# A change to a kernel

A Trainium2 kernel in raw Bass. Each change is traced through the code before it is run; then its result is given, and at the end why.

## The inputs

From the reference program:

~~~python
kernel_name = 'mk_decoder_postln_d4_seqx_r8_7cb74f'
~~~

The reference program's inputs, by name, type and shape:

~~~text
x: float32 [4, 256, 128]
ctx_768: float32 [4, 1601, 96]
mask_BxS2_bf1: bool [4, 1601]
L0_attn_WQ: float32 [128, 128]
L0_attn_WK: float32 [128, 128]
L0_attn_WV: float32 [128, 128]
L0_xattn_Wq: float32 [128, 128]
L0_xattn_Wk: float32 [96, 128]
L0_xattn_Wv: float32 [96, 128]
L0_xattn_Wo: float32 [128, 128]
L0_ffn_Ws1: float32 [128, 64]
L0_ffn_Ws2: float32 [64, 128]
L0_ffn_W1: float32 [8, 128, 64]
L0_ffn_W2: float32 [8, 64, 128]
L0_ffn_Wr: float32 [128, 8]
L1_attn_Wq: float32 [128, 128]
L1_attn_Wk: float32 [128, 128]
L1_attn_Wv: float32 [128, 128]
L1_attn_g_scale: float32 []
L1_xattn_Wq: float32 [128, 128]
L1_xattn_bq: float32 [128]
L1_xattn_Wk: float32 [96, 128]
L1_xattn_bk: float32 [128]
L1_xattn_Wv: float32 [96, 128]
L1_xattn_bv: float32 [128]
L1_ffn_router_prob: float32 [4, 256, 4]
L1_ffn_norm_w: float32 [128]
L1_ffn_norm_b: float32 [128]
L1_ffn_q_w: float32 [128, 128]
L1_ffn_q_b: float32 [128]
L1_ffn_k_w: float32 [128, 128]
L1_ffn_k_b: float32 [128]
L1_ffn_v_w: float32 [128, 128]
L1_ffn_v_b: float32 [128]
L1_ffn_o_w: float32 [128, 128]
L1_ffn_o_b: float32 [128]
L2_attn_Wq: float32 [128, 128]
L2_attn_Wk: float32 [128, 128]
L2_attn_Wv: float32 [128, 128]
L2_attn_Wo: float32 [128, 128]
L2_attn_bo: float32 [128]
L2_attn_gamma: float32 [128]
L2_attn_beta: float32 [128]
L2_xattn_Wq: float32 [128, 128]
L2_xattn_bq: float32 [128]
L2_xattn_Wk: float32 [96, 128]
L2_xattn_bk: float32 [128]
L2_xattn_Wv: float32 [96, 128]
L2_xattn_bv: float32 [128]
L2_xattn_W1: float32 [128, 256]
L2_xattn_b1: float32 [256]
L2_xattn_W2: float32 [256, 128]
L2_xattn_b2: float32 [128]
L2_ffn_gate_w: float32 [8, 128]
L2_ffn_gate_b: float32 [8]
L2_ffn_up_w: float32 [8, 408, 128]
L2_ffn_up_b: float32 [8, 408]
L2_ffn_gp_w: float32 [8, 408, 128]
L2_ffn_gp_b: float32 [8, 408]
L2_ffn_down_w: float32 [8, 128, 408]
L2_ffn_down_b: float32 [8, 128]
L3_attn_in_proj_w: float32 [4, 384, 128]
L3_attn_in_proj_b: float32 [4, 384]
L3_attn_out_proj_w: float32 [4, 128, 128]
L3_attn_out_proj_b: float32 [4, 128]
L3_attn_ffn1_w: float32 [4, 512, 128]
L3_attn_ffn1_b: float32 [4, 512]
L3_attn_ffn2_w: float32 [4, 128, 512]
L3_attn_ffn2_b: float32 [4, 128]
L3_attn_ln1_w: float32 [4, 128]
L3_attn_ln1_b: float32 [4, 128]
L3_attn_ln2_w: float32 [4, 128]
L3_attn_ln2_b: float32 [4, 128]
L3_attn_final_w: float32 [128]
L3_attn_final_b: float32 [128]
L3_xattn_Wq: float32 [128, 1024]
L3_xattn_Wk: float32 [96, 1024]
L3_xattn_Wv: float32 [96, 1024]
L3_xattn_Wo: float32 [1024, 128]
L3_xattn_bo: float32 [128]
L3_ffn_weight_q: int8 [128, 128]
L3_ffn_weight_scale: float32 [128]
L3_ffn_bias: float32 [128]
~~~

## The kernel

This version passes the check below. Parts that the changes do not touch are left out, as marked.

~~~python
from contextlib import ExitStack
import numpy as np
import concourse.bass as bass
from concourse import mybir
F32 = mybir.dt.float32
F32R = mybir.dt.float32r
BF16 = mybir.dt.bfloat16
I8 = mybir.dt.int8
U8 = mybir.dt.uint8
I32 = mybir.dt.int32
ALU = mybir.AluOpType
ACT = mybir.ActivationFunctionType
AX = mybir.AxisListType
NB, T, D = 4, 256, 128
NKEY, CD = 1601, 96
CR = CD + 2
NKT = 13
# ... lines 18 to 21 left out
CH = [0, 400, 800, 1199]
CHN = 402
KT0 = [128 * k for k in range(12)] + [NKEY - 128]
NLAYER = 15
# ... lines 26 to 28 left out
def layer_columns():
    lay = []
    def add(**kw):
        off, got = 0, {}
        for k, n in kw.items():
            got[k] = (off, n)
            off += n
        got["_n"] = off
        lay.append(got)
    add(q=128, k=128, v=128, band=512)
    add(q=512, k=512, v=128, o=128, qv=4, lo=2, tail=1, seln=512, seld=512)
    add(s1=64, w1=512, s2=128, w2=512, r=8, idx=16)
    add(q=512, k=512, v=128, kv=4, lo=2, bl=128, g=1, seln=512, seld=512)
    add(q=128, k=128, v=128, qb=1)
    add(q=512, k=512, v=128, o=128, qv=4, kv=4, lo=2, nw=1, nb=1, mt=256, mr=256, vb=128, ob=128, seln=256, seld=256)
    add(q=128, k=128, v=128, o=128, bo=128, ga=128, be=128)
    add(q=512, k=512, v=128, qv=4, lo=2, tail=1, w1=256, b1=2, w2=256, b2=128, seln=512, seld=512)
    add(gp=NE * FE, up=NE * FE, dn=NE * 4 * 128, gb=32, ub=32, gw=8, gwb=8, idx=16)
# ... lines 47 to 53 stand in the diff
SLOT_COLS = [max(LAY[i]["_n"] for i in range(p, NLAYER, 2)) for p in range(2)]
class Later:
    def matmul(self, *a, **k):
        return "matmul", a, k
    def transpose(self, *a, **k):
        return "transpose", a, k
    def activation(self, *a, **k):
        return "activation", a, k
    def copy(self, *a, **k):
        return "copy", a, k
    def tensor_copy(self, *a, **k):
        return "tensor_copy", a, k
    def tensor_scalar(self, *a, **k):
        return "tensor_scalar", a, k
    def tensor_tensor(self, *a, **k):
        return "tensor_tensor", a, k
    def scalar_tensor_tensor(self, *a, **k):
        return "scalar_tensor_tensor", a, k
    def tensor_reduce(self, *a, **k):
        return "tensor_reduce", a, k
    def reciprocal(self, *a, **k):
        return "reciprocal", a, k
# ... lines 76 to 79 left out
    def memset(self, *a, **k):
        return "memset", a, k
    def dma_start(self, *a, **k):
        return "dma_start", a, k
LATER = Later()
WAIT = "wait"
# ... lines 86 to 90 left out
def cost(eng, call):
    name, a, k = call
    n = columns(a[0])
    if eng == "pe":
        passes = 4 if a[2].dtype == F32 else 1
        rows = a[0].shape[0]
        side = 4 if rows <= 32 else 2 if rows <= 64 else 1
        return max(64, n) * passes / side / 2400.0
    if eng == "act":
        return 0.2 + n / 1400.0
    if eng == "dve":
        return 0.07 + max(n, columns(a[1]) if name == "tensor_reduce" else 0) / 960.0
    if eng == "pool":
# ... lines 104 to 111 stand in the diff
        self.q = {e: [] for e in ("pe", "act", "dve", "pool", "sp")}
        self.n = {e: 0 for e in self.q}
        self.seen = {e: {} for e in self.q}
        self.dma = 0
        self.idle = {e: 0.0 for e in self.q}
        self.done = {}
        self.start = 0.0
    def put(self, eng, fn, waits, inc=True):
        call, need, at = fn(LATER), {}, self.idle[eng]
        def walk(w):
            at = 0.0
            for x in w:
                if isinstance(x, list):
                    at = max(at, walk(x))
                elif x is not None:
                    at = max(at, self.done[x])
                    if self.seen[eng].get(x[0], 0) < x[1]:
                        need[x[0]] = max(need.get(x[0], 0), x[1])
            return at
        self.start = max(at, walk(list(waits)) + 0.06)
        self.seen[eng].update(need)
        end = self.start + cost(eng, call)
        self.idle[eng] = self.start + 0.05 if eng == "sp" else end
        token = None
        if inc == "dma":
            token, self.dma = (f"d{self.dma}", 16), self.dma + 1
        elif inc:
            k = self.n[eng]
            self.n[eng] += 1
            token = (f"{eng}{k // self.PER}", k % self.PER + 1)
        if token:
            self.done[token] = end
        self.q[eng].append((need, call, token and token[0], 16 if inc == "dma" else 1))
        return token
class Pool:
    def __init__(self, tiles):
        self.free = [(t, []) for t in tiles]
    def take(self):
        return self.free.pop(0)
    def give(self, tile, tokens):
        self.free.append((tile, list(tokens)))
class Stream:
    pass
def decoder(nc, A, out, stop=NLAYER, dbg=None):
    Q = Queues()
    procs = []
    def pe(fn, *w, inc=True):
        return Q.put("pe", fn, w, inc)
    def act(fn, *w):
        return Q.put("act", fn, w)
    def dve(fn, *w):
        return Q.put("dve", fn, w)
    def pool(fn, *w):
        return Q.put("pool", fn, w)
    def dma(fn, *w):
        return Q.put("sp", fn, w, "dma")
    with ExitStack() as ctx:
        def sb(name, cols, dt=F32, rows=128):
            return ctx.enter_context(nc.sbuf_tensor(name, [rows, cols], dt))
        def ps(name, cols):
            return ctx.enter_context(nc.psum_tensor(name, [128, cols], F32))
# ... lines 173 to 175 left out
        P2, PM, PA = Pool(ps2), Pool(psm), Pool([psa])
        wslot = [sb("wslot0", SLOT_COLS[0]), sb("wslot1", SLOT_COLS[1])]
        X = sb("X", NB * T)
        XO = sb("XO", NB * T)
        cst = sb("cst", 128 + 1)
        ident = cst[:, 0:128]
        neg_half = cst[:, 128:129]
        ones_row = sb("ones_row", 128, rows=1)
        bone = sb("bone", 256)
        identr = sb("identr", 128, F32R)
        cmr = [sb(f"cmr{i}", 384, F32R) for i in range(1)]
        wqb = sb("wqb", 128, BF16)
        wqi = sb("wqi", 32, I32)
        identb = sb("identb", 128, BF16)
        streams = []
        for i in range(2):
            S = Stream()
            S.i = i
# ... lines 194 to 200 stand in the diff
            S.xT = sb(f"xT{i}", T)
            S.z = sb(f"z{i}", T)
            S.xb = sb(f"xb{i}", T)
            S.sm = sb(f"sm{i}", 192)
            S.hb = ctx.enter_context(nc.sbuf_tensor(f"hb{i}", [128, 512], BF16))
            S.war = []
            S.ctx_free = []
            S.batches = [2 * i, 2 * i + 1]
            streams.append(S)
        t_cst = dma(lambda e: e.dma_start(cst[:, :], A["cst"]))
# ... lines 211 to 213 left out
        w_tok = [None] * NLAYER
        ended = [[] for _ in range(NLAYER)]
        def load_weights(L, waits):
            n = LAY[L]["_n"]
            w_tok[L] = dma(lambda e: e.dma_start(wslot[L % 2][:, 0:n], A[f"w{L}"]), waits)
        load_weights(0, [])
        load_weights(1, [])
        t_ones = pool(lambda e: e.memset(ones_row[:, :], 1.0))
# ... lines 222 to 227 left out
        t_id = [t_cst, t_idr, t_idb]
        def W(L, name, rows=128):
            o, n = LAY[L][name]
            return wslot[L % 2][0:rows, o:o + n]
        def xrow(b):
            return X[:, b * T:(b + 1) * T]
        def v2(ap):
            return ap.rearrange("p (t d) -> p t d", t=2)
        def bank():
            while not PM.free:
                yield WAIT
            return PM.take()
        def ln(S, z, dst, eps, w):
            st = S.sm[:, 0:12]
            mv = S.sm[:, 12:16]
            rs = S.sm[:, 16:18]
# ... lines 244 to 250 left out
        def turn(S, src, dst, w, scale=None, bias=None, wb=None):
# ... lines 252 to 261 left out
        def rows_out(S, lhs, rhs, w):
            m, free = yield from bank()
            n = len(lhs)
            for i in range(2):
                for k in range(n):
                    t = pe(lambda e, i=i, k=k: e.matmul(m[:, 128 * i:128 * i + 128], lhs[k][:, 128 * i:128 * i + 128],
                                                        rhs[k], start=(k == 0), stop=(k == n - 1)),
                           w, free, inc=(i == 1 and k == n - 1))
            return m, t
        def residual(S, b, m, t, base, wb):
# ... lines 272 to 280 stand in the diff
        def heads(S, b, L, d, src, srcw, cross, cw, c=C8, causal=False, norm=False):
            R, _ = slots(d)
            G, H = 128 // R, 128 // d
            NG, NQ = H // G, H // 4
            E1 = d + 1
            nkt = NKT if cross else 2
            Vv = S.V[:, 0:nkt * H * E1].rearrange("p (k h e) -> p k h e", k=nkt, h=H)
            PT = S.PT
            O = PT[:, 0:256 * NQ].rearrange("p (q n) -> p q n", q=NQ)
            On, rden = PT[:, 1024:1280], PT[:, 1280:1536]
            tq, hq = PT[:, 1536:1792], PT[:, 1792:2048]
# ... lines 292 to 340 stand in the diff
                                              stop=True), wt, free)
                    return m, t
                def split(name, vec, dst, lo, w):
                    m, t = yield from project(name, vec, T)
                    if norm:
                        a = act(lambda e: e.copy(tq, m[:, 0:T]), t, w)
                        s = act(lambda e: e.activation(hq, m[:, 0:T], ACT.Square), t, w)
                        PM.give(m, [a, s])
                        m2, free = yield from bank()
# ... lines 350 to 358 left out
                            t = dve(lambda e: e.tensor_scalar(tq, tq, W(L, "kv")[:, g:g + 1], None, ALU.add), t)
# ... lines 360 to 364 left out
                    else:
                        t = dve(lambda e: e.tensor_scalar(tq, m[:, 0:T], W(L, vec)[:, g:g + 1], None, ALU.add), t, w)
                        PM.give(m, [t])
                    h = dve(lambda e: e.tensor_copy(hq.bitcast(F32R), tq), t)
                    return h
                if cross:
                    kt_ = []
                    for ci, s0 in enumerate(CH):
                        m, free = yield from bank()
                        t = pe(lambda e, m=m, s0=s0: e.matmul(m[:, 0:CHN], W(L, "k", CR)[:, 128 * g:128 * g + 128],
                                                              S.ctx[0:CR, s0:s0 + CHN], start=True, stop=True), wt, free)
# ... lines 376 to 397 stand in the diff
                    if cross:
                        for qt in range(2):
                            for ci, s0 in enumerate(CH):
                                m, free = yield from bank()
                                t = pe(lambda e, m=m, r=r, qt=qt, s0=s0: e.matmul(
                                    m[:, 0:CHN], qbd[:, r, 128 * qt:128 * qt + 128], ks[:, s0:s0 + CHN], start=True,
# ... lines 404 to 410 stand in the diff
                    else:
                        m, free = yield from bank()
                        for qt in range(2):
                            t = pe(lambda e, m=m, r=r, qt=qt: e.matmul(
                                m[:, 256 * qt:256 * qt + 256], qbd[:, r, 128 * qt:128 * qt + 128], ks[:, 0:T], start=True,
                                stop=not causal), q_tok, k_tok, free)
                            if causal and qt == 0:
                                t = pe(lambda e, m=m: e.matmul(m[:, 0:256], identr[:, :], S.cm[:, 0:256], start=False,
                                                               stop=True), S.cm_tok, t_id)
                            elif causal:
                                t = pe(lambda e, m=m: e.matmul(m[:, 384:512], identr[:, :], S.cm[:, 0:128], start=False,
# ... lines 422 to 428 stand in the diff
                if cross:
                    mx = [dve(lambda e: e.tensor_reduce(
                        Mx[:, :, 0:128:R].rearrange("p t r -> p r t"),
                        part[:, 0:8 * G].rearrange("p (r t c) -> p r t c", r=G, t=2), AX.X, ALU.max, negate=True), mx)]
# ... lines 433 to 439 stand in the diff
                        mt.append(act(lambda e, r=r: e.copy(qbd[R * r:R * r + 1, r, :], m[R * r:R * r + 1, 0:T]), t))
                    else:
# ... lines 442 to 447 stand in the diff
                        yield WAIT
                    av, avw = PA.take()
                def weigh(k, Pb, pt):
                    part_q = causal and k == 1
                    for r in range(G):
                        h = g * G + r
                        o = 32 * (h % 4)
                        dst = av[o:o + E1, 128:256] if part_q else av[o:o + E1, 0:256]
                        rhs = Pb[:, 256 * r + 128:256 * r + 256] if part_q else Pb[:, 256 * r:256 * r + 256]
                        t = pe(lambda e, h=h, k=k, dst=dst, rhs=rhs: e.matmul(
                            dst, Vv[:, k, h, :], rhs, start=(k == 0), stop=(k == nkt - 1)), pt, vt, avw,
                            inc=(r == G - 1))
                    return t
                todo = None
                for k in range(nkt):
# ... lines 463 to 465 left out
                    s0 = KT0[k] if cross else 128 * k
# ... lines 467 to 481 left out
                    Pb = S.P[:, 1024 * (pn % 2):1024 * (pn % 2) + 256 * G]
                    if half:
                        so = s[:, 0:256 * G].rearrange("p (r n) -> p r n", r=G)[:, :, 128:256]
                        po = Pb.rearrange("p (r n) -> p r n", r=G)[:, :, 128:256]
                    else:
                        so, po = s[:, 0:256 * G], Pb
                    a = act(lambda e, so=so, po=po: e.activation(po, so, ACT.Exp, scale=c), t, p_free[pn % 2])
                    P2.give(s, [a])
                    yield
                    if todo:
                        p_free[todo[3]] = [weigh(*todo[:3])]
                    todo = (k, Pb, a, pn % 2)
                    pn += 1
# ... lines 495 to 507 stand in the diff
                    t = pe(lambda e, name=name, c0=c0, q=q: e.matmul(
                        m[:, c0:c0 + 256], W(L, name)[:, 128 * q:128 * q + 128], O[:, q, :], start=(q == 0),
                        stop=(q == NQ - 1)), o_tok, free)
            a = dve(lambda e: e.reciprocal(rden, m[:, 256:512]), t)
            a = dve(lambda e: e.tensor_tensor(On, m[:, 0:256], rden, ALU.mult), a)
            PM.give(m, [a])
            S.war = [last, a, t]
            return On, a
        def base_plus(S, b, bias, w):
            return pool(lambda e: e.tensor_tensor(v2(S.xb[:, :]), v2(xrow(b)),
                                                  bias.unsqueeze(1).to_broadcast([128, 2, 128]), ALU.add), w)
        def l0_attn(S, b, L, xw):
            tx = yield from turn(S, xrow(b), S.xT[:, :], [xw, S.war])
            wt = [w_tok[L], tx]
            q, k = S.PT[:, 0:256], S.PT[:, 256:512]
            vv = S.PT[:, 512:768]
            Sc, Pr, PT = S.PT[:, 768:1280], S.PT[:, 1280:1792], S.PT[:, 1792:2304]
# ... lines 525 to 544 left out
            ex = [act(lambda e, i=i: e.activation(Pr[:, 256 * i:256 * i + 256], Sc[:, 256 * i:256 * i + 256], ACT.Exp,
                                                  bias=nm_[:, i:i + 1], accum_out=sm_[:, i:i + 1]), a, S.war)
# ... lines 547 to 564 left out
        def l0_xattn(S, b, L, xw):
            cw = load_ctx(S, b)
            tx = yield from turn(S, xrow(b), S.xT[:, :], [xw, S.war])
# ... lines 568 to 703 left out
        def row_values(S, L, name, c0, V, wt, war):
            vt = []
            for k0 in range(0, NKT, 4):
                n = min(4, NKT - k0)
                m, free = yield from bank()
                rows = 128
                for k in range(n):
                    s0 = 128 * (k0 + k)
                    rows = min(128, NKEY - s0)
                    t = pe(lambda e, m=m, k=k, s0=s0, rows=rows: e.matmul(
                        m[0:rows, 128 * k:128 * k + 128], S.ctx[0:CR, s0:s0 + rows], W(L, name, CR)[:, c0:c0 + 128],
                        start=True, stop=True), wt, free)
                t = act(lambda e, m=m, k0=k0, n=n, rows=rows: e.copy(
                    V[0:rows, k0:k0 + n, :], m[0:rows, 0:128 * n].rearrange("p (k n) -> p k n", k=n)), t, war)
                PM.give(m, [t])
                vt.append(t)
                yield
            return vt
# ... lines 722 to 777 left out
            tx = dve(lambda e: e.tensor_tensor(S.xT[:, :], S.xT[:, :], W(L, "mt"), ALU.mult), tx)
            On, t = yield from heads(S, b, L, 16, S.xT[:, :], tx, False, None, c=float(128 ** -0.5))
            t = dve(lambda e: e.tensor_tensor(On, On, W(L, "mt"), ALU.mult), t)
# ... lines 781 to 871 left out
        def l2_ffn(S, b, L, xw):
# ... lines 873 to 953 left out
            pt, acc = yield from down(*pend)
            S.war = [pt, acc]
            return ln(S, S.z[:, :], xrow(b), LN_EPS, acc)
        def l3_attn(S, b, L, xw):
            first, last = L == 9, L == 12
# ... lines 959 to 969 left out
            tx = yield from turn(S, S.z[:, :], S.xT[:, :], [nrm, S.war], scale=W(L, "l1w"), bias=W(L, "l1b"), wb=w_tok[L])
            On, t = yield from heads(S, b, L, 8, S.xT[:, :], tx, False, None, causal=True)
            bp = base_plus(S, b, W(L, "ob"), [xw, w_tok[L], S.war])
            m, t = yield from rows_out(S, [On], [W(L, "o")], t)
            S.war = S.war + [t]
            x1 = dve(lambda e, m=m: e.tensor_tensor(xrow(b), m[:, 0:T], S.xb[:, :], ALU.add), t, bp, S.keep[b])
            PM.give(m, [x1])
            nrm = ln(S, xrow(b), S.z[:, :], LN_EPS, [x1, tx])
            bp = base_plus(S, b, W(L, "f2b"), [x1])
            yield
            tx = yield from turn(S, S.z[:, :], S.xT[:, :], [nrm, S.war], scale=W(L, "l2w"), bias=W(L, "l2b"))
# ... lines 981 to 1000 left out
            x2 = dve(lambda e, m=m: e.tensor_tensor(xrow(b), m[:, 0:T], S.xb[:, :], ALU.add), t, bp, nrm)
            PM.give(m, [x2])
            if not last:
                return [x2]
            yield
            a = ln(S, xrow(b), S.z[:, :], LN_EPS, [x2, tx])
            a = dve(lambda e: e.tensor_tensor(v2(S.z[:, :]), v2(S.z[:, :]),
                                              W(L, "fw").unsqueeze(1).to_broadcast([128, 2, 128]), ALU.mult), a)
            a = dve(lambda e: e.tensor_tensor(v2(S.z[:, :]), v2(S.z[:, :]),
                                              W(L, "fb").unsqueeze(1).to_broadcast([128, 2, 128]), ALU.add), a)
# ... lines 1011 to 1104 stand in the diff
            s = S.sm
            am, sc, ri = s[:, 26:28], s[:, 28:30], s[:, 30:32]
            magic = 12582912.0
            a = dve(lambda e: e.tensor_reduce(am, v2(xrow(b)), AX.X, ALU.max, apply_absolute_value=True), xw, S.war)
            a = dve(lambda e: e.tensor_scalar(sc, am, 1e-6, 1.0 / 127.0, ALU.max, ALU.mult), a)
            a = dve(lambda e: e.reciprocal(ri, sc), a)
            qz = S.PT[:, 0:256]
            t = [dve(lambda e, i=i: e.tensor_scalar(v2(qz)[:, i, :], v2(xrow(b))[:, i, :], ri[:, i:i + 1], magic, ALU.mult,
                                                    ALU.add), a, S.war) for i in range(2)]
            t = dve(lambda e: e.tensor_scalar(qz, qz, magic, 127.0, ALU.subtract, ALU.min), t)
            qb, qT = S.hb[:, 0:256], S.hb[:, 256:512]
# ... lines 1116 to 1119 left out
            for i in range(2):
                t = pe(lambda e, i=i: e.transpose(mb[:, 128 * i:128 * i + 128], qb[:, 128 * i:128 * i + 128],
                                                  identb[:, :]), t, free, t_id)
            t = act(lambda e: e.copy(qT, mb), t)
            PM.give(m, [t])
            bp = base_plus(S, b, W(L, "bi"), [xw, w_tok[L], S.war])
            m, t = yield from rows_out(S, [qT], [wqb[:, :]], [t, t_wqb])
            a = [dve(lambda e, i=i, m=m: e.scalar_tensor_tensor(
                v2(S.z[:, :])[:, i, :], m[:, 128 * i:128 * i + 128], sc[:, i:i + 1], W(L, "ws"), ALU.mult, ALU.mult), t,
                w_tok[L]) for i in range(2)]
            PM.give(m, a)
            a = dve(lambda e: e.tensor_tensor(S.z[:, :], S.z[:, :], S.xb[:, :], ALU.add), a, bp)
# ... lines 1132 to 1141 stand in the diff
        def run(S):
            xw = {b: [x_ready[b]] for b in S.batches}
            for L in range(stop):
                while w_tok[L] is None:
                    yield WAIT
                for b in S.batches:
                    xw[b] = yield from LAYERS[L](S, b, L, xw[b])
                    yield
                ended[L].append([S.war, list(xw.values())])
# ... lines 1151 to 1155 left out
        for S in streams:
            procs.append(Proc(run(S)))
        while procs:
            ready = [p for p in procs if not p.held]
# ... lines 1160 to 1170 left out
        for e in Q.q:
            for need, call, name, k in Q.q[e]:
                if name and name not in sems:
                    sems[name] = ctx.enter_context(nc.semaphore("s_" + name))
# ... lines 1175 to 1188 left out
        def _(eng):
            play(eng, "pe", {"matmul": eng.matmul, "transpose": eng.transpose})
        @block.scalar
        def _(eng):
            play(eng, "act", {"activation": eng.activation, "copy": eng.copy})
        @block.vector
        def _(eng):
# ... lines 1196 to 1198 left out
        def _(eng):
            play(eng, "pool", lanes(eng))
        @block.sync
        def _(eng):
            play(eng, "sp", {"dma_start": eng.dma_start})
def pack_inputs(I):
    f = np.float32
    I = {k: np.asarray(v) for k, v in I.items()}
    A = {}
    A["x"] = np.ascontiguousarray(I["x"])
    ctx = np.zeros((NB, CR, NKEY), f)
# ... lines 1210 to 1215 stand in the diff
    cst = np.zeros((128, 129), f)
    cst[:, 0:128] = np.eye(128, dtype=f)
    cst[:, 128] = -0.5
    A["cst"] = cst
    A["wq8"] = np.ascontiguousarray(I["L3_ffn_weight_q"].T).view(np.int32)
    Ws = [np.zeros((128, LAY[i]["_n"]), f) for i in range(NLAYER)]
    def put(L, name, a, rows=None):
        o, n = LAY[L][name]
        a = np.asarray(a)
        Ws[L][0:a.shape[0], o:o + a.shape[1]] = a
    def spread(w, d, which):
        R, _ = slots(d)
        G = 128 // R
# ... lines 1229 to 1234 left out
    def blocks(d, rows, value=1.0):
        R, _ = slots(d)
# ... lines 1237 to 1243 left out
    def lows(d, alibi=False):
        R, _ = slots(d)
# ... lines 1246 to 1252 left out
    def selectors(L, d):
        H = 128 // d
# ... lines 1255 to 1263 left out
    def ctxw(w, bias=None):
        o = np.zeros((CR, w.shape[1]), f)
        o[0:CD] = w
        if bias is not None:
            o[CD + 1] = bias
        return o
    def wide(v):
        return np.broadcast_to(v[None, :], (128, v.shape[0]))
    tail = np.ones((128, 1), f)
# ... lines 1273 to 1279 left out
    def cross(L, p, bq=None, bk=None, bv=None, mask=False):
# ... lines 1281 to 1330 left out
    mt = (np.arange(128)[:, None] < (128 >> (np.arange(T) // 64))[None, :]).astype(f)
# ... lines 1332 to 1375 left out
    for l in range(4):
        L = 9 + l
# ... lines 1378 to 1388 left out
        put(L, "f1b", I[p + "ffn1_b"][l].reshape(4, 128).T)
        put(L, "f2", I[p + "ffn2_w"][l].T.reshape(4, 128, 128).transpose(1, 0, 2).reshape(128, 512))
        put(L, "f2b", wide(I[p + "ffn2_b"][l]))
        for k, nm in (("l1w", "ln1_w"), ("l1b", "ln1_b"), ("l2w", "ln2_w"), ("l2b", "ln2_b")):
            put(L, k, I[p + nm][l][:, None])
        put(L, "fw", wide(I[p + "final_w"]))
        put(L, "fb", wide(I[p + "final_b"]))
        put(L, "qc", qc.reshape(128, 1024))
        put(L, "kc", kc)
        put(L, "cma", cma)
# ... lines 1399 to 1414 stand in the diff
    for i in range(NLAYER):
        A[f"w{i}"] = Ws[i]
    return A
def kernel(**inputs):
    import concourse.bacc as _bacc
    from concourse.bass_utils import run_bass_kernel_spmd as _run
# ... lines 1421 to 1431 left out
~~~

## The check

Each version is built for the chip and then run in the instruction-level simulator with its race detector on. The run must end, and the outputs must be finite and agree with the reference within bounds. A version can fail by a data race, a semaphore race, a deadlock, NaN or inf, wrong values, a read of memory that it has not written, or a refusal by the build. The simulator fills memory that was never written with NaN and refuses most reads of bytes that still belong to an earlier tile.

## Change 1, to the kernel above

~~~diff
--- before.py
+++ after.py
@@ -47,7 +47,7 @@
     for _ in range(4):
         add(q=512, k=512, v=128, o=128, qv=4, kv=4, lo=2, f1=512, f2=512, f1b=4, l1w=1, l1b=1, l2w=1, l2b=1,
             vb=128, ob=128, f2b=128, qc=1024, kc=256, cma=256, cm2=128, fw=128, fb=128, seln=512, seld=512)
-    add(q=2048, k=2048, v=1024, o=1024, lo=1, bo=128)
+    add(qt=1024, kt=8 * CD, vt=8 * CD, o=1024, bo=128, ta=16 * CD, tb=16 * 129)
     add(ws=128, bi=128)
     return lay
 LAY = layer_columns()
@@ -104,8 +104,8 @@
         return 0.15 + n / 500.0
     return 2.5 + n / 1500.0
 class Proc:
-    def __init__(self, gen):
-        self.gen, self.clock, self.held = gen, 0.0, False
+    def __init__(self, gen, clock=0.0):
+        self.gen, self.clock, self.held = gen, clock, False
 class Queues:
     PER = 6000
     def __init__(self):
@@ -194,7 +194,7 @@
             S.ctx = sb(f"ctx{i}", NKEY)
             S.msk = sb(f"msk{i}", MW, I32)
             S.ks = [sb(f"ks{i}_{j}", NKEY, F32R) for j in range(2)]
-            S.qbd = sb(f"qbd{i}", 1024, F32R)
+            S.qbd = [sb(f"qbd{i}_{j}", 1024, F32R) for j in range(2)]
             S.V = sb(f"V{i}", NKT * 16 * 9)
             S.P = sb(f"P{i}", 2048)
             S.PT = sb(f"PT{i}", 2 * NKT * 128)
@@ -272,9 +272,11 @@
             a = dve(lambda e: e.tensor_tensor(S.z[:, :], m[:, 0:T], base, ALU.add), t, wb)
             PM.give(m, [a])
             return ln(S, S.z[:, :], xrow(b), LN_EPS, a)
-        def load_ctx(S, b):
+        def load_ctx(S, b, mask=True):
             c = S.ctx
             a = dma(lambda e: e.dma_start(c[0:CR, :], A["ctx"][b]), S.ctx_free)
+            if not mask:
+                return [a]
             k = dma(lambda e: e.dma_start(S.msk[CD:CD + 1, :], A["mask"][b:b + 1, :]), S.ctx_free)
             k = dve(lambda e: e.tensor_scalar(c[CD:CD + 1, :], S.msk[CD:CD + 1, :].bitcast(U8)[:, 0:NKEY], -1.0, BIG, ALU.add, ALU.mult), a, k)
             return [a, k]
@@ -292,49 +294,19 @@
             Mx = PT[:, 2048:2304].rearrange("p (t c) -> p t c", t=2)
             hk = [PT[:, 2304:2304 + CHN], PT[:, 2304 + CHN:2304 + 2 * CHN]]
             part = S.sm[:, 64:128]
-            qbd = S.qbd[:, :].rearrange("p (r n) -> p r n", r=G) if G == 4 else \
-                S.qbd[:, 0:512].rearrange("p (r n) -> p r n", r=G)
+            qbds = [q[:, 0:256 * G].rearrange("p (r n) -> p r n", r=G) for q in S.qbd]
             wt = [w_tok[L], srcw, cw]
             loq, lok = W(L, "lo")[:, 0:1], W(L, "lo")[:, 1:2]
             war = list(S.war)
-            z0 = pool(lambda e: e.memset(S.qbd[:, :].bitcast(F32), 0.0), war)
+            z0 = [pool(lambda e: e.memset(S.qbd[j][:, :].bitcast(F32), 0.0), war) for j in range(2)]
             zm = pool(lambda e: e.memset(PT[:, 2048:2304], 0.0), war)
             vo = pool(lambda e: e.memset(Vv[:, :, :, d:d + 1], 1.0), war)
             if cross:
                 vo = pool(lambda e: e.memset(Vv[0:63, nkt - 1, :, d:d + 1], 0.0), vo)
-            vt = [vo]
-            for k0 in range(0, nkt, 4):
-                n = min(4, nkt - k0)
-                if cross and k0 + n == nkt:
-                    n = nkt - k0
-                m, free = yield from bank()
-                for k in range(n):
-                    o = m[:, 128 * k:128 * k + 128]
-                    if cross:
-                        s0 = KT0[k0 + k]
-                        t = pe(lambda e, o=o, s0=s0: e.matmul(o, S.ctx[0:CR, s0:s0 + 128], W(L, "v", CR), start=True,
-                                                              stop=True), wt, free)
-                    else:
-                        bias = "vb" in LAY[L]
-                        t = pe(lambda e, o=o, k=k, bias=bias: e.matmul(o, src[:, 128 * k:128 * k + 128], W(L, "v"),
-                                                                       start=True, stop=not bias), wt, free)
-                        if bias:
-                            t = pe(lambda e, o=o: e.matmul(o, ones_row[0:1, :], W(L, "vb", 1), start=False, stop=True),
-                                   t_ones)
-                vsrc = m[:, 0:128 * n].rearrange("p (k h e) -> p k h e", k=n, h=H)
-                scale = W(L, "tail") if cross and k0 + n == nkt else 1.0
-                t = act(lambda e, k0=k0, n=n, vsrc=vsrc, scale=scale: e.activation(
-                    Vv[:, k0:k0 + n, :, 0:d], vsrc, ACT.Copy if scale == 1.0 else ACT.Identity, scale=scale), t, war, wt)
-                PM.give(m, [t])
-                vt.append(t)
-                yield
-            last_av = list(war)
+            free_, o_tok, state, ready, weighed = [list(war), list(war)], [], [[zm]], {}, [0]
             p_free = [list(war), list(war)]
-            q_free, k_free, o_tok, mx_free = [z0] + war, [war, war], [], [zm]
-            pn = 0
-            av = None
-            for g in range(NG):
-                ks = S.ks[g % 2]
+            def prepare(g):
+                ks, qbd = S.ks[g % 2], qbds[g % 2]
                 def project(name, sep, cols):
                     m, free = yield from bank()
                     t = pe(lambda e: e.matmul(m[:, 0:T], W(L, name)[:, 128 * g:128 * g + 128], src, start=True,
@@ -376,22 +348,22 @@
                         hi = hk[ci % 2]
                         a = act(lambda e, m=m, hi=hi: e.copy(hi.bitcast(F32R), m[:, 0:CHN]), t, kt_[-2:], war)
                         a = dve(lambda e, m=m, hi=hi, s0=s0: e.scalar_tensor_tensor(
-                            ks[:, s0:s0 + CHN], hi, lok, m[:, 0:CHN], ALU.mult, ALU.add), a, k_free[g % 2])
+                            ks[:, s0:s0 + CHN], hi, lok, m[:, 0:CHN], ALU.mult, ALU.add), a, free_[g % 2])
                         PM.give(m, [a])
                         kt_.append(a)
                         yield
                     k_tok = kt_
                 else:
-                    h = yield from split("k", "kv", ks, lok, [mx_free, war])
+                    h = yield from split("k", "kv", ks, lok, [state[0], war])
                     k_tok = [dve(lambda e: e.scalar_tensor_tensor(ks[:, 0:T], hq, lok, tq, ALU.mult, ALU.add), h,
-                                 k_free[g % 2])]
+                                 free_[g % 2])]
                     yield
-                h = yield from split("q", "qv", None, loq, [k_tok, mx_free, war])
+                h = yield from split("q", "qv", None, loq, [k_tok, state[0], war])
                 q_tok = []
                 for r in range(G):
                     q_tok.append(dve(lambda e, r=r: e.scalar_tensor_tensor(
                         qbd[R * r:R * r + R, r, :], hq[R * r:R * r + R, :], loq[R * r:R * r + R, :],
-                        tq[R * r:R * r + R, :], ALU.mult, ALU.add), h, q_free))
+                        tq[R * r:R * r + R, :], ALU.mult, ALU.add), h, free_[g % 2], z0[g % 2]))
                 yield
                 mx = []
                 for r in range(G):
@@ -404,7 +376,7 @@
                                     stop=True), q_tok, k_tok, free)
                                 at = (r * 2 + qt) * 4 + ci
                                 t = dve(lambda e, m=m, at=at: e.tensor_reduce(part[:, at:at + 1], m[:, 0:CHN], AX.X,
-                                                                              ALU.max), t, mx_free)
+                                                                              ALU.max), t, state[0])
                                 PM.give(m, [t])
                                 mx.append(t)
                                 yield
@@ -422,7 +394,7 @@
                                                                stop=True))
                         t = dve(lambda e, m=m, r=r: e.tensor_reduce(
                             Mx[:, :, R * r:R * r + 1], m[:, :].rearrange("p (t n) -> p t n", t=2), AX.X, ALU.max,
-                            negate=True), t, mx_free)
+                            negate=True), t, state[0])
                         PM.give(m, [t])
                         mx.append(t)
                         yield
@@ -433,7 +405,7 @@
                 m, free = yield from bank()
                 for qt in range(2):
                     t = pe(lambda e, qt=qt: e.transpose(m[:, 128 * qt:128 * qt + 128], Mx[:, qt, :], ident), mx, free, t_id)
-                mx_free = [t]
+                state[0] = [t]
                 mt = []
                 for r in range(G):
                     if r % 2:
@@ -442,6 +414,46 @@
                         mt.append(dve(lambda e, r=r: e.tensor_copy(qbd[R * r:R * r + 1, r, :], m[R * r:R * r + 1, 0:T]), t))
                 PM.give(m, mt)
                 yield
+                ready[g] = [mt, q_tok, k_tok]
+            def prepare_all():
+                for g in range(NG):
+                    while weighed[0] < g - 1:
+                        yield WAIT
+                    yield from prepare(g)
+            procs.append(Proc(prepare_all(), Q.start))
+            vt = [vo]
+            for k0 in range(0, nkt, 4):
+                n = min(4, nkt - k0)
+                if cross and k0 + n == nkt:
+                    n = nkt - k0
+                m, free = yield from bank()
+                for k in range(n):
+                    o = m[:, 128 * k:128 * k + 128]
+                    if cross:
+                        s0 = KT0[k0 + k]
+                        t = pe(lambda e, o=o, s0=s0: e.matmul(o, S.ctx[0:CR, s0:s0 + 128], W(L, "v", CR), start=True,
+                                                              stop=True), wt, free)
+                    else:
+                        bias = "vb" in LAY[L]
+                        t = pe(lambda e, o=o, k=k, bias=bias: e.matmul(o, src[:, 128 * k:128 * k + 128], W(L, "v"),
+                                                                       start=True, stop=not bias), wt, free)
+                        if bias:
+                            t = pe(lambda e, o=o: e.matmul(o, ones_row[0:1, :], W(L, "vb", 1), start=False, stop=True),
+                                   t_ones)
+                vsrc = m[:, 0:128 * n].rearrange("p (k h e) -> p k h e", k=n, h=H)
+                scale = W(L, "tail") if cross and k0 + n == nkt else 1.0
+                t = act(lambda e, k0=k0, n=n, vsrc=vsrc, scale=scale: e.activation(
+                    Vv[:, k0:k0 + n, :, 0:d], vsrc, ACT.Copy if scale == 1.0 else ACT.Identity, scale=scale), t, war, wt)
+                PM.give(m, [t])
+                vt.append(t)
+                yield
+            pn = 0
+            av = None
+            for g in range(NG):
+                while g not in ready:
+                    yield WAIT
+                mt, q_tok, k_tok = ready[g]
+                ks, qbd = S.ks[g % 2], qbds[g % 2]
                 quad = g * G // 4
                 if g * G % 4 == 0:
                     while not PA.free:
@@ -495,13 +507,14 @@
                     yield
                 t = weigh(*todo[:3])
                 p_free[todo[3]] = [t]
-                q_free, k_free[g % 2] = [t], [t]
+                free_[g % 2] = [t]
+                weighed[0] = g + 1
+                last = [t]
                 if (g + 1) * G % 4 == 0:
                     t = act(lambda e, quad=quad, av=av: e.copy(O[:, quad, :], av[:, 0:256]), t, war)
                     PA.give(av, [t])
                     o_tok.append(t)
                 yield
-            last = q_free
             m, free = yield from bank()
             for name, c0 in (("seln", 0), ("seld", 256)):
                 for q in range(NQ):
@@ -1011,94 +1024,155 @@
             a = dve(lambda e: e.tensor_tensor(S.z[:, :], S.z[:, :], XO[:, b * T:(b + 1) * T], ALU.add), a, S.keep[b])
             S.war = S.war + [a]
             return ln(S, S.z[:, :], xrow(b), LN_EPS, a)
+        def l3_tables(L):
+            ta, tb = W(L, "ta"), W(L, "tb").rearrange("p (h n) -> p h n", n=129)
+            got = []
+            for h0 in (0, 1, 8, 9):
+                r = 64 * (h0 % 2)
+                for which in range(2):
+                    m, free = yield from bank()
+                    for i in range(4):
+                        j = (h0 + 2 * i) // 2
+                        kv = W(L, "kt" if which == 0 else "vt")[r:r + 64, CD * j:CD * j + CD]
+                        if which == 0:
+                            o, lhs, rhs = m[:, CD * i:CD * i + CD], W(L, "qt")[r:r + 64, 128 * j:128 * j + 128], kv
+                        else:
+                            o, lhs, rhs = m[0:CD, 128 * i:128 * i + 128], kv, W(L, "o")[r:r + 64, 128 * j:128 * j + 128]
+                        t = pe(lambda e: e.matmul(o, lhs, rhs, start=True, stop=True), w_tok[L], free)
+                    if which == 0:
+                        dst = ta.rearrange("p (h n) -> p h n", n=CD)[:, h0:h0 + 7:2, :]
+                        src = m[:, 0:4 * CD].rearrange("p (h n) -> p h n", n=CD)
+                    else:
+                        dst = tb[0:CD, h0:h0 + 7:2, 0:128]
+                        src = m[0:CD, :].rearrange("p (h n) -> p h n", n=128)
+                    t = act(lambda e: e.copy(dst, src), t)
+                    PM.give(m, [t])
+                    got.append(t)
+                    yield
+            tables.append(got)
         def l3_xattn(S, b, L, xw):
             c = 0.125
-            cw = load_ctx(S, b)
+            cw = load_ctx(S, b, mask=False)
             war = list(S.war)
             tx = yield from turn(S, xrow(b), S.xT[:, :], [xw, war])
-            wt = [w_tok[L], tx, cw]
+            if S is streams[0] and b == S.batches[0]:
+                yield from l3_tables(L)
+            while not tables:
+                yield WAIT
+            tab = tables[0]
             bp = base_plus(S, b, W(L, "bo"), [xw, w_tok[L], war])
-            V = S.V[:, 0:1664].rearrange("p (k n) -> p k n", k=NKT)
-            PTs = [S.PT[:, 1664 * j:1664 * j + 1664].rearrange("p (k n) -> p k n", k=NKT) for j in range(2)]
-            P = S.P[:, 0:NKEY]
-            hi = S.P[:, 1616:1616 + CHN]
-            lo = W(L, "lo")
-            q4 = S.qbd[:, :].rearrange("p (a n) -> p a n", a=4)
-            sums = S.sm[:, 40:44]
-            rb = S.xb2
-            acc = bp
-            v_free, k_free, q_free, p_free, pt_free = war, [war, war], war, war, [war, war]
-            hi_free = war
-            on_free = war
-            for p in range(8):
-                vt = yield from row_values(S, L, "v", 128 * p, V, wt, v_free)
-                k_tok, q_tok = [[], []], [[], []]
+            vals = S.V[:, 0:NKT * (CD + 1)]
+            vt = dma(lambda e: e.dma_start(vals, A["ctxt"][b]), war)
+            kh, kl = S.ks
+            one = dve(lambda e: e.memset(kh[CD:CD + 1, :].bitcast(F32), 1.0), war)
+            k_tok = act(lambda e: e.copy(kh[0:CD, :], S.ctx[0:CD, :]), cw, war)
+            k_tok = dve(lambda e: e.scalar_tensor_tensor(kl[0:CD, :], kh[0:CD, :].bitcast(F32), -1.0, S.ctx[0:CD, :],
+                                                         ALU.mult, ALU.add), k_tok)
+            k_tok = [k_tok, one]
+            TA, TB = W(L, "ta"), W(L, "tb", CD + 1)
+            O = S.PT[0:CD + 1, 0:512]
+            part, mxs, rs = S.sm[:, 64:80], S.sm[:, 80:84], S.sm[:, 84:88]
+            free_, ready, weighed, part_free = [list(war), list(war)], {}, [0], [war]
+            def prepare(p):
+                qb = S.qbd[p % 2]
+                m, free = yield from bank()
                 for j in range(2):
                     h = 2 * p + j
+                    t = pe(lambda e: e.matmul(m[0:CD, 256 * j:256 * j + 256], TA[:, CD * h:CD * h + CD], S.xT[:, :],
+                                              start=True, stop=True), tab, tx, free)
+                hi = act(lambda e: e.copy(qb[0:CD, 0:512], m[0:CD, :]), t, free_[p % 2])
+                q_tok = dve(lambda e: e.scalar_tensor_tensor(qb[0:CD, 512:1024], qb[0:CD, 0:512].bitcast(F32), -1.0,
+                                                             m[0:CD, :], ALU.mult, ALU.add), hi)
+                PM.give(m, [q_tok])
+                yield
+                mx = []
+                for i in range(4):
                     for ci, s0 in enumerate(CH):
                         m, free = yield from bank()
-                        t = pe(lambda e, m=m, s0=s0, h=h: e.matmul(m[:, 0:CHN], W(L, "k", CR)[:, 128 * h:128 * h + 128],
-                                                                   S.ctx[0:CR, s0:s0 + CHN], start=True, stop=True), wt,
-                               free)
-                        a = act(lambda e, m=m: e.copy(hi.bitcast(F32R), m[:, 0:CHN]), t, hi_free)
-                        a = dve(lambda e, m=m, s0=s0, j=j: e.scalar_tensor_tensor(
-                            S.ks[j][:, s0:s0 + CHN], hi, lo, m[:, 0:CHN], ALU.mult, ALU.add), a, k_free[j])
-                        hi_free = [a]
-                        PM.give(m, [a])
-                        k_tok[j].append(a)
+                        t = pe(lambda e: e.matmul(m[:, 0:CHN], qb[0:CD, 128 * i:128 * i + 128], kh[0:CD, s0:s0 + CHN],
+                                                  start=True, stop=True), hi, k_tok, free)
+                        t = dve(lambda e: e.tensor_reduce(part[:, 4 * i + ci:4 * i + ci + 1], m[:, 0:CHN], AX.X, ALU.max),
+                                t, part_free[0])
+                        PM.give(m, [t])
+                        mx.append(t)
                         yield
-                    m, free = yield from bank()
-                    t = pe(lambda e, m=m, h=h: e.matmul(m[:, 0:T], W(L, "q")[:, 128 * h:128 * h + 128], S.xT[:, :],
-                                                        start=True, stop=True), wt, free)
-                    a = dve(lambda e, m=m, j=j: e.tensor_copy(q4[:, 2 * j, :], m[:, 0:T]), t, q_free)
-                    a = dve(lambda e, m=m, j=j: e.scalar_tensor_tensor(
-                        q4[:, 2 * j + 1, :], q4[:, 2 * j, :].bitcast(F32), -1.0, m[:, 0:T], ALU.mult, ALU.add), a)
-                    PM.give(m, [a])
-                    q_tok[j] = [a]
-                    yield
+                t = dve(lambda e: e.tensor_reduce(mxs, part.rearrange("p (a c) -> p a c", a=4), AX.X, ALU.max, negate=True),
+                        mx)
+                m, free = yield from bank()
+                for i in range(4):
+                    t = pe(lambda e: e.matmul(m[CD:CD + 1, 128 * i:128 * i + 128], mxs[:, i:i + 1], ident, start=True,
+                                              stop=True), t, free, t_id)
+                part_free[0] = [t]
+                t = act(lambda e: e.copy(qb[CD:CD + 1, 0:512], m[CD:CD + 1, :]), t)
+                PM.give(m, [t])
+                ready[p] = [t, q_tok]
+            def prepare_all():
+                for p in range(8):
+                    while weighed[0] < p - 1:
+                        yield WAIT
+                    yield from prepare(p)
+            procs.append(Proc(prepare_all(), Q.start))
+            p_free, o_free, acc = [war, war], war, bp
+            pn = 0
+            for p in range(8):
+                while p not in ready:
+                    yield WAIT
+                q_tok, qb = ready[p], S.qbd[p % 2]
                 while not PA.free:
                     yield WAIT
                 av, avw = PA.take()
-                rcs = []
+                def weigh(ks_, Pb, pt):
+                    for j, k in enumerate(ks_):
+                        t = pe(lambda e: e.matmul(av[0:CD + 1, :], vals[:, (CD + 1) * k:(CD + 1) * (k + 1)],
+                                                  Pb[:, 512 * j:512 * j + 512], start=(k == 0), stop=(k == NKT - 1)),
+                               pt, vt, avw)
+                    return t
+                todo = None
+                for k0 in range(0, NKT, 2):
+                    ks_ = list(range(k0, min(k0 + 2, NKT)))
+                    while not P2.free:
+                        yield WAIT
+                    s, free = P2.take()
+                    for j, k in enumerate(ks_):
+                        o, s0 = s[:, 512 * j:512 * j + 512], KT0[k]
+                        pe(lambda e: e.matmul(o, kh[0:CD + 1, s0:s0 + 128], qb[0:CD + 1, 0:512], start=True, stop=False),
+                           free, q_tok, k_tok, inc=False)
+                        pe(lambda e: e.matmul(o, kh[0:CD, s0:s0 + 128], qb[0:CD, 512:1024], start=False, stop=False),
+                           inc=False)
+                        t = pe(lambda e: e.matmul(o, kl[0:CD, s0:s0 + 128], qb[0:CD, 0:512], start=False, stop=True))
+                    n = 512 * len(ks_)
+                    Pb = S.P[:, 1024 * (pn % 2):1024 * (pn % 2) + n]
+                    a = act(lambda e: e.activation(Pb, s[:, 0:n], ACT.Exp, scale=c), t, p_free[pn % 2])
+                    P2.give(s, [a])
+                    yield
+                    if todo:
+                        p_free[todo[3]] = [weigh(*todo[:3])]
+                    todo = (ks_, Pb, a, pn % 2)
+                    pn += 1
+                    yield
+                t = weigh(*todo[:3])
+                p_free[todo[3]] = [t]
+                free_[p % 2] = [t]
+                weighed[0] = p + 1
+                yield
+                ot = act(lambda e: e.copy(O, av[0:CD + 1, :]), t, o_free)
+                PA.give(av, [ot])
                 for i in range(2):
-                    pts = []
+                    m, free = yield from bank()
                     for j in range(2):
-                        sl = slice(128 * i, 128 * i + 128)
-                        got, p_free = yield from soft_rows(
-                            S, [(q4[:, 2 * j, sl], S.ks[j]), (q4[:, 2 * j + 1, sl], S.ks[j])], c, [q_tok[j], k_tok[j]], P,
-                            p_free, PTs[j], pt_free[j], 18)
-                        rcs.append(dve(lambda e, i=i, j=j: e.reciprocal(sums[:, 2 * i + j:2 * i + j + 1], S.sm[:, 24:25]),
-                                       got, on_free))
-                        pts += got
-                    for k in range(NKT):
-                        n = min(128, NKEY - 128 * k)
-                        for j in range(2):
-                            t = pe(lambda e, i=i, j=j, k=k, n=n, av=av: e.matmul(
-                                av[64 * j:64 * j + 64, 128 * i:128 * i + 128], V[0:n, k, 64 * j:64 * j + 64],
-                                PTs[j][0:n, k, :], start=(k == 0), stop=(k == NKT - 1)), pts, vt, avw,
-                                inc=(k == NKT - 1 and j == 1))
-                    pt_free = [[t], [t]]
+                        h = 2 * p + j
+                        t = pe(lambda e: e.matmul(m[:, 129 * j:129 * j + 129], O[:, 256 * j + 128 * i:256 * j + 128 * i + 128],
+                                                  TB[:, 129 * h:129 * h + 129], start=True, stop=True), ot, free)
+                    o_free = [t]
+                    r = dve(lambda e: e.reciprocal(rs[:, 2 * i:2 * i + 2], m[:, 128:258:129]), t)
+                    for j in range(2):
+                        base = S.xb if p == 0 and j == 0 else S.z
+                        acc = dve(lambda e: e.scalar_tensor_tensor(
+                            v2(S.z[:, :])[:, i, :], m[:, 129 * j:129 * j + 128], rs[:, 2 * i + j:2 * i + j + 1],
+                            v2(base[:, :])[:, i, :], ALU.mult, ALU.add), r, acc)
+                    PM.give(m, [acc])
                     yield
-                v_free, k_free, q_free = [t], [[p_free, t], [p_free, t]], [p_free, t]
-                m, free = yield from bank()
-                sw = []
-                for i in range(2):
-                    a = dve(lambda e, i=i: e.tensor_copy(
-                        S.sw[:, 128 * i:128 * i + 128].rearrange("p (a c) -> p a c", a=2),
-                        sums[:, 2 * i:2 * i + 2].unsqueeze(2).to_broadcast([128, 2, 64])), rcs, on_free)
-                    u = pe(lambda e, m=m, i=i: e.matmul(m[:, 128 * i:128 * i + 128], S.sw[:, 128 * i:128 * i + 128], ident,
-                                                        start=True, stop=True), a, free, t_id)
-                a = act(lambda e, m=m: e.copy(rb[:, 0:T], m[:, 0:T]), u, on_free)
-                PM.give(m, [a])
-                a = dve(lambda e, av=av: e.tensor_tensor(rb[:, T:2 * T], av[:, 0:T], rb[:, 0:T], ALU.mult), a, t)
-                PA.give(av, [a])
-                m, t = yield from rows_out(S, [rb[:, T:2 * T]], [W(L, "o")[:, 128 * p:128 * p + 128]], a)
-                on_free = [t, a]
-                base = S.xb[:, :] if p == 0 else S.z[:, :]
-                acc = dve(lambda e, m=m, base=base: e.tensor_tensor(S.z[:, :], m[:, 0:T], base, ALU.add), t, acc)
-                PM.give(m, [acc])
-                yield
-            S.war = [t, acc, p_free, v_free]
+            S.war = [t, acc]
             S.ctx_free = list(S.war)
             return ln(S, S.z[:, :], xrow(b), LN_EPS, acc)
         def l3_ffn(S, b, L, xw):
@@ -1132,10 +1206,9 @@
             S.war = [t, a]
             return ln(S, S.z[:, :], xrow(b), LN_EPS, a)
         cm_done = []
+        tables = []
         for S in streams:
             S.cm_layer, S.cm, S.cm_tok, S.keep = None, None, [], {}
-            S.xb2 = sb(f"rb{S.i}", 2 * T)
-            S.sw = sb(f"sw{S.i}", 256)
         LAYERS = [l0_attn, l0_xattn, l0_ffn, l1_attn, l1_xattn, l1_ffn, l2_attn, l2_xattn, l2_ffn, l3_attn, l3_attn,
                   l3_attn, l3_attn, l3_xattn, l3_ffn]
         out_tok = []
@@ -1210,6 +1283,12 @@
     ctx[:, 0:CD] = I["ctx_768"].transpose(0, 2, 1)
     ctx[:, CD + 1] = 1.0
     A["ctx"] = ctx
+    ctxt = np.zeros((NB, 128, NKT, CD + 1), f)
+    for k, s0 in enumerate(KT0):
+        r = 63 if k == NKT - 1 else 0
+        ctxt[:, r:, k, 0:CD] = I["ctx_768"][:, s0 + r:s0 + 128]
+        ctxt[:, r:, k, CD] = 1.0
+    A["ctxt"] = ctxt.reshape(NB, 128, NKT * (CD + 1))
     mask = np.zeros((NB, 4 * MW), np.uint8)
     mask[:, 0:NKEY] = np.ascontiguousarray(I["mask_BxS2_bf1"]).view(np.uint8)
     A["mask"] = mask.view(np.int32)
@@ -1399,16 +1478,15 @@
         put(L, "cm2", cm2)
         selectors(L, 8)
     p = "L3_xattn_"
-    def twice(w):
-        w = w.reshape(w.shape[0], 16, 1, 64)
-        return np.broadcast_to(w, (w.shape[0], 16, 2, 64)).reshape(w.shape[0], 2048)
-    put(13, "q", twice(I[p + "Wq"]))
-    put(13, "k", twice(ctxw(I[p + "Wk"])))
-    put(13, "v", ctxw(I[p + "Wv"]))
-    put(13, "o", I[p + "Wo"].reshape(8, 128, 128).transpose(1, 0, 2).reshape(128, 1024))
-    lo = np.zeros((128, 1), f)
-    lo[64:] = -1.0
-    put(13, "lo", lo)
+    def paired(w):
+        return w.reshape(8, 128, w.shape[1]).transpose(1, 0, 2).reshape(128, 8 * w.shape[1])
+    put(13, "qt", paired(I[p + "Wq"].T))
+    put(13, "kt", paired(I[p + "Wk"].T))
+    put(13, "vt", paired(I[p + "Wv"].T))
+    put(13, "o", paired(I[p + "Wo"]))
+    tb = np.zeros((CD + 1, 16, 129), f)
+    tb[CD, :, 128] = 1.0
+    put(13, "tb", tb.reshape(CD + 1, 16 * 129))
     put(13, "bo", wide(I[p + "bo"]))
     put(14, "ws", wide(I["L3_ffn_weight_scale"]))
     put(14, "bi", wide(I["L3_ffn_bias"]))
~~~

### Trace

1. Hunks in order.
   - `layer_columns`: layer 13 becomes `qt, kt, vt, o, bo, ta, tb`; this sets `SLOT_COLS[1]`.
   - `Proc`: gains a start clock.
   - `S.qbd`: one tile of 1024 F32R columns becomes two per stream.
   - `load_ctx`: gains `mask=False`.
   - `heads`: group preparation moves to a second process with `free_`, `state`, `ready`, `weighed`; the V projection follows the spawn.
   - `l3_tables`, `l3_xattn`: new; they touch `ta`, `tb`, `S.V`, `S.ks`, `S.qbd`, `S.P`, `S.PT`, `sm[:, 64:88]` and all PSUM pools.
   - `xb2` and `sw` are removed and `tables` added.
   - Host: `ctxt`, `paired`, `tb`.

2. Layer 13 width. Old: 2048 + 2048 + 1024 + 1024 + 1 + 128 = 6273. New: 1024 + 768 + 768 + 1024 + 128 + 1536 + 2064 = 7312. Layers 9 and 11 are 5650 wide, so slot 1 grows by 1039 columns, 4156 bytes. The second `qbd` adds 4096 bytes on each of two streams, 8192. Removed: `xb2` 2048 and `sw` 1024 per stream, 6144. The net growth is 6204 bytes per partition, so a total is worth forming.

3. Shared tiles, in bytes per partition: X 4096, XO 4096, cst 516, ones_row 512, bone 1024, identr 512, cmr 1536, wqb 256, wqi 128, identb 256. Sum 12932; `ones_row` has one row but still takes its columns on every partition.
   Each stream: ctx 6404, msk at least 1604 (401 words hold 1601 mask bytes), ks 12808, qbd 8192, V 7488, P 8192, PT 13312, xT, z and xb 3072, sm 768, hb 1024. Sum 62864; two streams 125728.
   `wslot1` is 7312 × 4 = 29248.

4. `wslot0` rests on layer 8: `gp=NE * FE, up=NE * FE, dn=NE * 4 * 128, gb=32, ub=32, gw=8`. The definitions of `NE` and `FE` are left out. `gw=8` gives NE = 8, and `gb=32` with `dn`'s factor 4 gives four chunks per expert; if a chunk is taken as 128, FE = 512 is the natural reading. Width: 3 × 4096 + 32 + 32 + 8 + 8 + 16 = 12384, or 49536 bytes.
   Total after: 12932 + 125728 + 29248 + 49536 = 217444. Total before: 211240.

5. Limit. The Trainium skill's SBUF page gives 224 KiB active less 16 KiB of DMA-descriptor scratch on trn2, about 208 KiB = 212992 bytes. The old total fits with 1752 bytes spare, which agrees with the passing kernel. The new total is 4452 bytes over. Could a removed tile close it? `xb2` and `sw` are already subtracted. Do lifetimes overlap? Every tile enters the same `ExitStack` and lives to the end. It would fit only with FE at or below about 440, or with a smaller scratch set in the left-out lines of `kernel`.

6. Tables. With h0 = 0 the heads are 0, 2, 4, 6 and r = 0; with h0 = 9 they are 9, 11, 13, 15, r = 64 and j = 4..7. `paired(Wq.T)` puts head 2j in rows 0:64 and head 2j+1 in rows 64:128 of block j, so `ta` is Wq_h Wk_hᵀ (128 × 96) and `tb` is Wv_h Wo_h (96 × 128). Do two row tiles write one bank? Within a bank r is constant, and refills wait for the bank's free tokens. `tb[CD, :, 128] = 1.0` arrives by the weight DMA, and the ACT copy writes only rows 0:96, columns 0:128. That closes.

7. Who writes row 96 of the operands? `kh[CD:CD+1]` is memset to 1.0 and its token is in `k_tok`; `qb[CD:CD+1, 0:512]` gets the negated maxima, whose token is `ready[p][0]`. Scores wait on both. The maxima matmul writes one row at partition 96, a legal column start. For the last key tile, KT0 = 1473 and 1473 + 128 = 1601; `ctxt` zeroes rows 0:63 there, since tile 11 ends at 1535. No key counts twice.

8. Buffer reuse for p = 0, 1, middle 4, last 7. `prepare(4)` needs `weighed[0] >= 3`, by which time `free_[0]` holds group 2's last weigh token. The `hi` copy waits on it. `part` waits on `part_free`, the PE read of `mxs` that follows the reduction of `part`. For `rs`, `acc` of (p, 1, 0) waits on `acc` of (p, 0, 1) on DVE before the next `rs[:, 0:2]` write; the second pair is covered likewise by (p+1, 0, 0). `O` waits on `o_free`. These close.

9. Output: `m[:, 128:258:129]` names columns 128 and 257, the two sums. `base` is `S.xb` for p = 0, j = 0 in both halves, then `S.z`. `av[0:CD + 1, :]` needs 512 columns; the width of `psa` is left out.

10. `heads`: can the two processes starve each other? `prepare(g)` waits only for group g-2, and the consumer waits for `ready[g]`; the banks of `PM` are returned after each use, and `prepare` never takes from `PA`, whose bank the consumer can keep across that wait. Group 0 and 1 need nothing weighed. `ks` and `qbd` both wait on `free_[g % 2]`, `qbd` also on `z0`; `Mx` and `tq`/`hq` wait on `state[0]`. The deferred stream waits for `tables` holding no PSUM. No cycle is seen.

11. The data flow traced is sound; the riskiest ordering, reuse of `qb`, is closed by `free_[p % 2] = [t]`. The finding that remains is the allocation: 217444 bytes against 212992, met at build before anything runs. It depends on FE = 512 and the ordinary scratch, both inferred. The forecast is that the build finds no space; a pass is the alternative if either inference is wrong.

Verdict before the run: the build refuses it (chance of passing: 40 in 100).

### Result

The version passed the check.

## Why change 1 passed

A near version failed with a data race:

~~~text
RaceCondition: Serialization hazard (Pool instruction with Q7 core 6 writing SBUF partitions 96-111 then Pool instruction with Q7 core 0 writing SBUF partitions 96-111): the earlier instruction is Pool instruction #352 and engine Pool is only synchronized with Pool instructions through #350 when the current instruction issues; two Q7 cores both reading, or both writing, the same 16 SBUF partitions at the same time can corrupt data and hang the Pool engine (seen on trn2 hardware). Make the Pool engine wait for the earlier instruction's completion before it issues the current one.
Earlier instruction:
[cut]
~~~

From that version to this one:

~~~diff
--- before.py
+++ after.py
@@ -1065,5 +1065,5 @@
             vt = dma(lambda e: e.dma_start(vals, A["ctxt"][b]), war)
             kh, kl = S.ks
-            one = pool(lambda e: e.memset(kh[CD:CD + 1, :].bitcast(F32), 1.0), war)
+            one = dve(lambda e: e.memset(kh[CD:CD + 1, :].bitcast(F32), 1.0), war)
             k_tok = act(lambda e: e.copy(kh[0:CD, :], S.ctx[0:CD, :]), cw, war)
             k_tok = dve(lambda e: e.scalar_tensor_tensor(kl[0:CD, :], kh[0:CD, :].bitcast(F32), -1.0, S.ctx[0:CD, :],
~~~

The easiest place to break was the constant row under the key operand: `one = dve(lambda e: e.memset(kh[CD:CD + 1, :].bitcast(F32), 1.0), war)`. CD is 96, so this write starts at partition 96.

In the near version Pool issued it. The Q7 cores of a Pool instruction are counted from the operand's start partition, so core 0 writes partition 96, in the 96-111 block that the message prints. In a Pool instruction over all 128 partitions, that block belongs to core 6. The likely partner is `base_plus`, issued just before in the same function: it writes `S.xb` over all partitions from 0. The memset waited only on `war`, copied before `bp` existed, so nothing made Pool wait for it. The message says the same: #352 is the earlier instruction and Pool was synchronized only through #350. The deciding rule, about two cores on one 16-partition block, comes from the message and holds even for different tensors.

With the memset on DVE the hazard has no second Pool instruction. The other Pool calls visible in the touched code start at partition 0, `Vv[0:63, ...]` included, so their cores keep one map. Data order holds too: `war` covers earlier users of `kh`, and `k_tok = [k_tok, one]` makes the score matmuls wait. The pass settles only the check.

On a chip. No chip run of this version is shown, and a pass in the simulator leaves that open.

The trace in hindsight. Steps 4 and 5 went wrong. Step 4 took FE = 512 as "the natural reading" of `gp=NE * FE`, and step 5 took the Trainium skill's roughly 208 KiB as the builder's exact limit. The build accepted the kernel, so at least one of these does not hold as used; the run does not say which. The arithmetic recounts correctly: growth 6204 bytes, total 217444. The old total fitting with 1752 bytes spare was offered as agreement, but it confirmed neither input. The printed code fixes only the growth, 6204 bytes, and the printed inputs give `L2_ffn_gp_w` as [8, 408, 128], not 512, so this total should not have carried the verdict.

Step 7 quoted the row memset and closed its data ordering, but never asked which engine issues it or what its start partition means. The printed `dve(` beside `base_plus`'s `pool(` would have raised the Q7 question and closed it. Step 11 therefore named reuse of `qb` as the riskiest ordering and passed over this one. Step 8 and the conclusion of step 10 stand on recount.

To carry over. When a change adds a one-row write at a nonzero start partition, check which engine issues it; on Pool, compare its Q7 core map with the neighbouring Pool instructions and look for a completion wait, even if the tensors differ. A space total that rests on an inferred dimension or an approximate limit should not decide the verdict.
